# A change to a kernel

A Trainium2 kernel in raw Bass. Each change is traced through the code before it is run; then its result is given, and at the end why.

## The inputs

The reference program's inputs, by name, type and shape:

~~~text
x: float32 [6250, 128]
src: int32 [206250]
dst: int32 [206250]
edge_attr_128: float32 [206250, 128]
edge_attr_128_n2: float32 [206250, 128]
L0_gnn_W_lin: float32 [128, 128]
L0_gnn_W_gcn: float32 [128, 128]
L0_gnn_b_gcn: float32 [128]
L0_gnn_gamma: float32 [128]
L0_gnn_beta: float32 [128]
L1_gnn_Wq: float32 [128, 128]
L1_gnn_bq: float32 [128]
L1_gnn_Wk: float32 [128, 128]
L1_gnn_bk: float32 [128]
L1_gnn_Wv: float32 [128, 128]
L1_gnn_bv: float32 [128]
L1_gnn_Wo: float32 [128, 128]
L1_gnn_bo: float32 [128]
~~~

## The kernel

This version passes the check below. Parts that the changes do not touch are left out, as marked.

~~~python
from contextlib import ExitStack
import concourse.bass as bass
from concourse import mybir
F32 = mybir.dt.float32
I32 = mybir.dt.int32
BF16 = mybir.dt.bfloat16
F16 = mybir.dt.float16
ALU = mybir.AluOpType
ACT = mybir.ActivationFunctionType
AX_X = mybir.AxisListType.X
P = 128
D = 128
# ... lines 13 to 18 left out
TILES = -(-N // P)
NT = TILES + TILES % 2
SN = P // HEADS
PARTS = P // SN
STILES = -(-N // SN)
W = E // P
TAIL = E - W * P
USED = W + 1
# ... lines 27 to 31 left out
SGC = 3
SGE = SGC * P
VW = D + 1
# ... lines 35 to 38 left out
PAD_KEY = P * P - 1
# ... lines 40 to 50 left out
STREAMS = 8
KRING = 3
STEPS = -(-USED // STREAMS)
SHORT = STREAMS - (USED - (STEPS - 1) * STREAMS)
# ... lines 55 to 57 left out
HIS, LOS = 14, 16
# ... lines 59 to 66 left out
GROUPS_T = P // GN
QUADS = HC // 4
QUADS_T = GROUPS_T // 4
HOTS_T = GROUPS_T // HC
# ... lines 71 to 73 left out
HG = 6
HM, HN = HG * HIS, HG * LOS
# ... lines 76 to 83 left out
PART_USUAL = (5, 3)
USUAL = sum(PART_USUAL)
REST = sum(PART_EXTRA) - USUAL
UNITS = 2 * STILES + USUAL
# ... lines 88 to 91 left out
OTHERS = 2
TURNS = 3
POOL_STEPS = (110, 136)
SENT_BY = ((0, 0), (56, 38), (STEPS, 114))
# ... lines 96 to 98 left out
BATCH_T, GSTS = 10, 4
# ... lines 100 to 102 left out
assert USED <= COLS and COLS % (2 * SC) == 0 and COLS % HC == 0 and HOT_STEPS == 2 * NT + 1 and PAD_KEY // P >= TILES
assert TILES < KW and 4 * GW <= 512 and GROUPS_T % HC == 0 and HOTS_K % 2 == 0 and 2 * KW_NODES >= 8 + 7 and N // 8 * 8 <= N < P * P
assert (STEPS - POOL_STEPS[1]) * ROWS_EVERY <= STILES and STILES % 2 == 0 and GW % 2 == 0
# ... lines 106 to 110 left out
assert HIS * LOS >= STILES and HIS % 2 == 0 and HM <= P and HALF_TILES * 2 == STILES and all(n % 2 == 0 and n <= 1024 for n in PART_EXTRA) and REST % XRING == 0
def stream(s):
    return s * (STEPS - 1) + max(s - SHORT, 0), STEPS - (s < SHORT)
def need(eng, sem, count):
    if not isinstance(count, int) or count > 0:
        eng.wait_ge(sem, count)
# ... lines 117 to 137 left out
        at[0], engines=[engine], min_val=0, max_val=at[1],
# ... lines 139 to 149 left out
def column(ap, shape):
    return ap.rearrange("p (t a) -> p t a", a=1).to_broadcast(shape)
def row_of(ap, shape):
    return ap.rearrange("p (a d) -> p a d", a=1).to_broadcast(shape)
def in_pairs(ap, n):
    return ap.rearrange("p c (a w) -> p c a w", a=1).to_broadcast([P, ap.shape[1], n // 2, 2])
# ... lines 156 to 159 left out
def load(nc, m, sp):
    dst, src = m["keys"]["dst"], m["keys"]["src"]
    for turn, (t, k, shift, loaded) in enumerate(((m["raw"]["src"], src, 0, "src_loaded"), (m["next"], dst, 1, "keys_loaded"))):
# ... lines 163 to 165 left out
    load_key(m, sp, "dst", m["raw"]["dst"], "keys_loaded")
# ... lines 167 to 170 left out
    for n in ("b_gcn", "gamma", "beta", "bo"):
        sp.dma_start(m["w"][n][:, :], m["arg"][n].rearrange("(a d) -> a d", a=1).to_broadcast([P, D])).then_inc(m["w_loaded"], 16)
    load_x(m, sp)
    for end, pads in zip(PART_ENDS, PART_PADS):
        for j in range(pads // P):
            sp.dma_start(in_partitions(m["table_s"][end + j * P:end + j * P + P, :]), m["pad_rows"][:, :, :]).then_inc(m["pads_stored"], 16)
# ... lines 177 to 184 left out
def constants(nc, m, pool):
    c = Chain(pool, m["pool_chain"])
    pool.memset(m["raw"]["src"][:, :], PAD_KEY).then_inc(m["paddings"], 1)
    for t in ("iota_l", "ruler"):
        last = pool.iota(m[t][:, :], [[1, m[t].shape[1]]], base=0, channel_multiplier=0, allow_small_or_imprecise_dtypes=True)
    last.then_inc(m["consts"], 1)
    for t in (m["raw"]["dst"], m["next"]):
        pool.memset(t[:, :], PAD_KEY)
# ... lines 193 to 195 left out
    pool.memset(m["pad_rows"][:, :, KEY_AT:KEY_AT + 1], float(PAD_KEY))
# ... lines 197 to 199 left out
    for t in ("iota_n", "iota_s"):
        pool.iota(m[t][:, :], [[1, m[t].shape[1]]], base=0, channel_multiplier=0, allow_small_or_imprecise_dtypes=True)
    pool.iota(m["iota_h"][:, :], [[0, HEADS], [1, SN]], base=0, channel_multiplier=0, allow_small_or_imprecise_dtypes=True)
    c(pool.memset(m["same"][:, :, :], 1.0))
    c(pool.affine_select(out=m["same"][:, :, :], in_=m["same"][:, :, :], compare_op=ALU.is_ge, fill=0.0, base=0,
                         pattern=[[0, STREAMS // 2], [-HIS, HG]], channel_multiplier=1))
    pool.affine_select(out=m["same"][:, :, :], in_=m["same"][:, :, :], compare_op=ALU.is_ge, fill=0.0, base=HIS - 1,
                       pattern=[[0, STREAMS // 2], [HIS, HG]], channel_multiplier=-1)
# ... lines 208 to 217 left out
    c(pool.memset(m["out_b"][:, :], 0.0))
# ... lines 219 to 228 left out
    for first, n, wide in ((0, GROUPS_T, GN), (GROUPS_T, P // 8, 8)):
        part = m["members"][:, first:first + n]
        c(pool.affine_select(out=part, in_=part, compare_op=ALU.is_ge, fill=0.0, base=0, pattern=[[-wide, n]], channel_multiplier=1))
        c(pool.affine_select(out=part, in_=part, compare_op=ALU.is_ge, fill=0.0, base=wide - 1, pattern=[[wide, n]], channel_multiplier=-1))
    c(pool.affine_select(out=m["out_b"][:, :], in_=m["out_b"][:, :], compare_op=ALU.not_equal, fill=-BIG, base=0,
# ... lines 234 to 243 left out
def tile_groups(dve, c, totals, gc, base, ng, ngi, first, end):
    c(dve.tensor_scalar(ng, totals, float(gc * P - 1), None, ALU.add))
# ... lines 246 to 248 left out
    c(dve.tensor_scalar(ng, ng, float(-(-2 ** 13 // gc)), None, ALU.mult))
# ... lines 250 to 255 left out
    c(dve.tensor_tensor_scan(end, ng, first, 0.0, ALU.add, ALU.add))
    c(dve.tensor_tensor(first, end, ng, ALU.subtract))
def source_counts(nc, m, dve, c):
    whole, tiles = m["whole"], m["tiles"]
    c(dve.tensor_scalar(whole, m["raw"]["src"][:, :], SN_BITS + LO_BITS, None, ALU.arith_shift_right))
    for w in range(2):
        last = dve.tensor_copy(m["his"][:, :, w], whole)
    c(last)
    c(dve.tensor_scalar(whole, m["raw"]["src"][:, :], SN_BITS, None, ALU.arith_shift_right))
    c(dve.tensor_copy(tiles, whole))
    c(dve.tensor_scalar(whole, whole, LOS - 1, None, ALU.bitwise_and))
# ... lines 267 to 278 stand in the diff
        need(dve, m["src_hot_read"], q - 1)
        for hot_n, key, wide in (("hot_hi", "his", HIS), ("hot_lo", "los", LOS)):
            last = dve.tensor_tensor(m[hot_n][k][:, 0:n, :].rearrange("p c (l w) -> p c l w", w=2),
                                     m["iota_l"][:, 0:wide].rearrange("p (a l w) -> p a l w", a=1, w=2).to_broadcast([P, n, wide // 2, 2]),
                                     in_pairs(m[key][:, first:first + n, :], wide), ALU.is_equal)
        last.then_inc(m["src_hot"], 1)
    dve.wait_ge(m["consts"], 2)
    c(dve.tensor_reduce(m["delta"][:, :], m["ident"][0:HM, 0:HM].rearrange("p (c h) -> p h c", h=HIS), AX_X, ALU.add))
    half = STREAMS // 2
    for part in range(2):
        for h in range(2):
            dve.wait_ge(m["src_hot_read"], half * (h + 1))
# ... lines 291 to 300 stand in the diff
def tile_hots(m, dve, i):
    dve.tensor_tensor(m["among"][i % AMONG].rearrange("p (s t w) -> p s t w", s=STREAMS, w=2),
                      m["ruler"][:, :].rearrange("p (a t w) -> p a t w", a=1, w=2).to_broadcast([P, STREAMS, STILES // 2, 2]),
                      in_pairs(m["keys_t"][:, i, :, :], STILES), ALU.is_equal).then_inc(m["hot_ready"], 1)
def part_base(m, dve, c, part):
    n, base = STILES, (m["row_base"], m["second_base"])[part]
    total, start, end = (m[t][:, part, :] for t in ("cnt_s", "start_s", "end_s"))
    c(dve.memset(base[:, 0, :], 0.0))
    for q in range(STREAMS):
        at = q % 2 * HIS * LOS
        c(dve.tensor_tensor(base[:, q + 1, :] if q < STREAMS - 1 else total, base[:, q, :],
                            m["bank"][part * STREAMS // 2 + q // 2][:, at:at + n], ALU.add))
    c(dve.memset(end, 0.0))
    c(dve.tensor_tensor_scan(start, total, end, 0.0, ALU.add, ALU.add))
    c(dve.tensor_tensor(start, start, total, ALU.subtract))
    if part:
# ... lines 317 to 322 stand in the diff
        last = dve.tensor_copy(m["second_row"][one, :], m["second_base"][one, :, :].rearrange("p s t -> p (s t)")[:, b * LANES_BANK:(b + 1) * LANES_BANK])
    last.then_inc(m["row_base_ready"], 1)
    dve.wait_ge(m["row_base_ready"], 2)
def count_sources(nc, m, pe):
    half = STREAMS // 2
    for q in range(STREAMS):
        _, n = stream(q)
        k, at = q % 2, q % half * HN
        pe.wait_ge(m["src_hot"], q + 1)
        for part, (begin, end) in enumerate(((0, FIRST_STEPS), (FIRST_STEPS, n))):
            for g in range(begin, end, HG):
                j = min(HG, end - g)
                last = pe.matmul(m["bank"][part * 2 + q // half][0:j * HIS, at:at + j * LOS], m["hot_hi"][k][:, g:g + j, :].rearrange("p c h -> p (c h)"),
# ... lines 336 to 346 stand in the diff
    for k, n in enumerate(("Wk", "Wv", "W_lin")):
        last = pe.transpose(m["bank"][4][:, k * D:(k + 1) * D], m["w"][n][:, :], m["ident"][:, :])
    last.then_inc(m["w_transposed"], 1)
    pe.wait_ge(m["wT_ready"], 1)
    pe.matmul(m["bank"][5][:, 0:D], m["w_linT"][:, :], m["w"]["W_gcn"][:, :], start=True, stop=True).then_inc(m["w12_summed"], 1)
    pe.wait_ge(m["scaled_q"], 2)
    pe.matmul(m["bank"][6][:, :], m["wvT"][:, :], m["wo_heads"][:, :, :].rearrange("p h d -> p (h d)"), start=True, stop=True)
# ... lines 354 to 356 left out
def group_lists(nc, m, dve, c, part, stage):
    n, groups_in, base = STILES, PART_EXTRA[part], float(PART_BASE[part])
    total, start, end = (m[t][:, part, :] for t in ("cnt_s", "start_s", "end_s"))
    first, adj, step = (m[t][part] for t in ("first_s", "adj_s", "step_s"))
    steps_s, of_tile, past, at_f = (m[t][part] for t in ("steps_s", "of_tile_s", "past_s", "at_sf"))
    if stage == 0:
        dve.wait_ge(m["row_base_ready"], 2)
        at = part * (UNITS - STILES)
        c(dve.tensor_scalar(m["at_si"][:, at:at + n], start, float(PART_ENDS[part]), None, ALU.min))
        tile_groups(dve, c, total, SGC, base, step, m["ngi"][:, 0:n], first, end)
        c(dve.scalar_tensor_tensor(out=adj, in0=first, scalar=-float(SGE), in1=start, op0=ALU.mult, op1=ALU.add))
# ... lines 368 to 370 left out
        for k in range(2):
            half = slice(k * HALF_TILES, (k + 1) * HALF_TILES)
            for values, to in ((end, 0), (step, 1)):
                c(dve.scalar_tensor_tensor(out=m["tot_s"][part], in0=values[:, half], scalar=1.0, in1=m["ident"][:, 0:HALF_TILES], op0=ALU.mult, op1=ALU.mult,
                                           accum_out=of_tile[:, k, to:to + 1]))
            c(dve.tensor_scalar(steps_s[:, k, :], m["ones"][:, :], of_tile[:, k, 1:2], None, ALU.mult))
        c(dve.tensor_scalar(past[:, 0, :], m["iota_s"][:, 0:groups_in], of_tile[:, 0, 0:1], None, ALU.is_ge))
        dve.tensor_scalar(past[:, 1, :], m["iota_s"][:, 0:groups_in], of_tile[:, 1, 0:1], m["before"][:, HALF_TILES - 1:HALF_TILES], ALU.is_ge,
                          ALU.mult).then_inc(m["steps_s_ready"], 1)
    if stage == 1:
        dve.wait_ge(m["steps_s_ready"], part + 1)
        c(dve.tensor_scalar(at_f, m["iota_s"][:, 0:groups_in], float(SGE), adj[:, 0:1], ALU.mult, ALU.add))
        dve.wait_ge(m["lists_summed"], part + 1)
        usual, half = PART_USUAL[part], groups_in // 2
        before, rest = part * PART_USUAL[0], USUAL + part * (PART_EXTRA[0] - PART_USUAL[0])
        for h in range(2):
            at = slice(h * half, (h + 1) * half)
            c(dve.tensor_tensor(at_f[:, at], at_f[:, at], m["bank"][6 + h][:, 0:half], ALU.add))
            for begin, end_, to in ((0, usual, before), (usual, groups_in, rest)):
                i, j = max(begin, h * half), min(end_, (h + 1) * half)
                if i < j:
                    to = slice(to + i - begin, to + j - begin)
                    c(dve.tensor_copy(m["tile_si"][:, to], m["bank"][4 + h][:, i - h * half:j - h * half]))
                    c(dve.tensor_scalar(m["node_s"][:, to], m["bank"][4 + h][:, i - h * half:j - h * half], float(SN), None, ALU.mult))
        for begin, end_, to in ((0, usual, before), (usual, groups_in, rest)):
            to += STILES if to < USUAL else UNITS - USUAL
            c(dve.tensor_scalar(m["at_si"][:, to:to + end_ - begin], at_f[:, begin:end_], float(PART_ENDS[part]), None, ALU.min))
        dve.tensor_scalar(m["many_s"][:, part:part + 1], m["end_s"][:, part, n - 1:n], float(usual), None, ALU.is_gt).then_inc(m["lists_read"], 1)
        if part:
# ... lines 400 to 440 left out
def columns(i):
    return STREAMS if i < STEPS - 1 else STREAMS - SHORT
def sent_before(i):
    return sum(16 * columns(j) for j in range(i % KRING, min(i, STEPS), KRING))
def load_numbers(m, sp, i):
    u, first = i % KRING, STREAMS - columns(i)
    sp.dma_start(m["ring"][:, u, first:STREAMS, KEY_AT:KEY_AT + 1], m["sources"][:, i, first:STREAMS].rearrange("p (s a) -> p s a", a=1),
                 allow_slow_non_contiguous=True).then_inc(m["rows_loaded"][u], 16)
def load_rows(m, eng, i, loaded):
    rows, u = m["kv"][0:P * W, :].rearrange("(p j) w -> p j w", j=W), i % KRING
    need(eng, m["rows_sent"][u], sent_before(i))
    if i < STEPS - 1:
        for first, end in ((0, SHORT), (SHORT, STREAMS)):
            at, n = stream(first)
            eng.dma_start(m["ring"][:, u, first:end, 0:2 * D], rows[:, at + i:at + i + (end - first - 1) * n + 1:n, :]).then_inc(loaded[u], 16)
    else:
        at, n = stream(SHORT)
        eng.dma_start(m["ring"][:, u, SHORT:STREAMS - 1, 0:2 * D], rows[:, at + i:at + i + (STREAMS - SHORT - 2) * n + 1:n, :]).then_inc(loaded[u], 16)
        eng.dma_start(m["ring"][0:TAIL, u, STREAMS - 1, 0:2 * D], m["kv"][P * W:E, :]).then_inc(loaded[u], 16)
def scatter_rows(m, pool, i, paced):
    u, first = i % KRING, STREAMS - columns(i)
    for j in (i + 1,) if LATE <= i + 1 < STEPS else ():
        v, at = j % KRING, STREAMS - columns(j)
        need(pool, m["rows_sent"][v], sent_before(j))
        pool.tensor_copy(m["ring"][:, v, at:STREAMS, KEY_AT:KEY_AT + 1], m["sources"][:, j, at:STREAMS].rearrange("p (s a) -> p s a", a=1)).then_inc(m["keys_ready"], 1)
# ... lines 466 to 471 left out
    for k in range(first, STREAMS):
        n = TAIL if i == STEPS - 1 and k == STREAMS - 1 else P
# ... lines 474 to 476 left out
        pool.indirect_dma_start(out=m["table_s"], out_offset=bass.IndirectOffsetOnAxis(ap=m["place"][0:n, i, k:k + 1], axis=0),
                                in_=m["ring"][0:n, u, k, :], in_offset=None).then_inc(m["rows_sent"][u], 16)
def scatter_stage(nc, m):
    SORT_LISTS, LN, DEGREES, DEG_RATE, FEATURES = 6, 9, 16, 4, 17
# ... lines 481 to 484 left out
    def share(i, first, end, n):
        at = [min(max((j - first) * n // (end - first), 0), n) for j in (i, i + 1)]
        return range(at[0], at[1])
    def hots(i):
        return share(i, FIRST_HOT, STEPS - 1, HOTS)
    def degree_batches(i):
        return range(min(max((i - DEGREES) * DEG_RATE, 0), HOT_STEPS), min(max((i + 1 - DEGREES) * DEG_RATE, 0), HOT_STEPS))
    def early(of, i):
        return range(of(i).start, max(of(i).start, of(i).stop - 2))
    def late(of, i):
        return range(early(of, i - 1).stop, of(i).start) if i > 0 else range(0)
# ... lines 496 to 501 left out
    def key_step(b):
        return next(i for i in range(STEPS) if max(HOTS_K * b - HOTS_K // 2, 0) in hots(i))
# ... lines 504 to 512 left out
    halves = (slice(0, NT // 2), slice(NT // 2, NT))
# ... lines 514 to 585 left out
    def gpsimd(pool):
        pool.memset(m["ring"][:, :, :, ONE_AT:], 1.0).then_inc(m["ones_ready"], 1)
# ... lines 588 to 599 left out
    def vector(dve):
        c = Chain(dve, m["dve_chain"], m["chain_at"])
        one, two, three = m["temps"]
        dst, src = m["raw"]["dst"], m["raw"]["src"]
# ... lines 604 to 606 left out
        def rank(i):
            if i < STEPS - 1:
                hot(i + 1)
            for h in range(2):
# ... lines 611 to 613 left out
                if h == 0:
                    dve.tensor_tensor(m["products"][:, h, :, :].rearrange("p (b s) t -> p b (s t)", b=RANK_BANKS // 2), m["banks"][:, at, 0:LANES_BANK],
                                      m["among"][i % AMONG].rearrange("p (b x) -> p b x", b=RANK_BANKS)[:, at, :], ALU.mult).then_inc(m["selected"], 1)
# ... lines 617 to 647 left out
        def normal(i):
            shape = [P, NT // 2, D]
# ... lines 650 to 661 left out
            if i == LN + 6:
                dve.tensor_scalar(m["var"][:, :], m["stat"][:, :], 1.0 / D, EPS, ALU.mult, ALU.add).then_inc(m["sqrt_asked"], 1)
# ... lines 664 to 676 left out
        def starts(i):
# ... lines 678 to 681 left out
            if i == STARTS:
# ... lines 683 to 697 left out
                dve.scalar_tensor_tensor(out=junk[0:n, GROUPS_T:], in0=flat[0:n, 128 + GROUPS_T:128 + GROUPS_T + P // 8], scalar=float(P),
                                         in1=m["whole_eights"][0:n, :], op0=ALU.is_lt, op1=ALU.mult, accum_out=m["flag_in"][0:n, 2:3]).then_inc(m["flag_in_ready"], 1)
# ... lines 700 to 703 left out
        def split(i):
            shape = [P, NT // 2, D]
            for h, at in enumerate(halves):
                if i == SPLIT + h:
                    if h == 0:
                        dve.wait_ge(m["hw_read"], NT)
                    dve.tensor_tensor(m["acc"][:, at, :], m["acc"][:, at, :], column(m["dinv"][:, at], shape), ALU.mult).then_inc(m["scaled"], 1)
# ... lines 711 to 728 left out
        def add_up(t):
            dve.wait_ge(m["tile_summed"], t + 1)
            dve.tensor_reduce(m["acc"][:, t, :], m["bank"][6 + t % 2][:, 0:3 * D].rearrange("p (k d) -> p d k", k=3), AX_X, ALU.add).then_inc(m["tile_added"], 1)
# ... lines 732 to 751 left out
    def tensor(pe):
# ... lines 753 to 773 left out
        def group_sums(i):
            part = i - SORT_LISTS - 2
            if part in (0, 1):
                half = PART_EXTRA[part] // 2
                pe.wait_ge(m["steps_s_ready"], part + 1)
# ... lines 779 to 806 left out
        def start_sums(i):
            if i == DEGREES_END:
                pe.wait_ge(m["hw_read"], NT)
                pe.wait_ge(m["deg_ready"], 1)
                n, wide = NT, GROUPS_T + P // 8
                pe.matmul(flat[:, 0:n], m["below"][:, :], m["cnt"][:, 0:n], start=True, stop=True)
                pe.matmul(flat[:, 64:64 + n], m["ones"][:, :], m["cnt"][:, 0:n], start=False, stop=True, skip_group_check=True)
                pe.matmul(flat[0:TILES, 128:128 + wide], m["cnt"][:, 0:TILES], m["members"][:, :], start=False, stop=True, skip_group_check=True).then_inc(m["sums_d"], 1)
            if i == STARTS:
                pe.wait_ge(m["flag_in_ready"], 1)
                pe.matmul(flat[0:1, 256:259], m["ones"][:, 0:1], m["flag_in"][:, :], start=False, stop=True, skip_group_check=True).then_inc(m["flags_summed"], 1)
        def groups(j):
            b = keys_before(j)
            if b is not None:
# ... lines 821 to 823 left out
                for k in range(2):
                    last = pe.matmul(m["bank"][4 + e % 2][:, k * P:(k + 1) * P], m["key_rows"][:, b % KEY_RING, k:2 * P:2], m["ident_h"][:, :], start=(k == 0), stop=True,
                                     skip_group_check=True)
# ... lines 827 to 829 left out
            for x in range(QUADS):
                e = quad_event(j, x)
                need(pe, m["group_read"], e - 1)
                for g in range(4):
                    last = pe.matmul(m["bank"][4 + e % 2][:, g * GW:(g + 1) * GW], m["hot_l"][:, k, x * 4 + g, :], m["hot_w"][:, k, x * 4 + g, :], start=(g == 0), stop=True,
                                     skip_group_check=True)
# ... lines 836 to 839 left out
        def tile(t, quarter):
            out = m["bank"][6 + t % 2][:, 0:3 * D]
            first, end = (TILES * q // HOTS_T for q in (quarter, quarter + 1))
# ... lines 843 to 890 left out
def one_hot(dve, out, iota, keys, first_node, shape, compare=ALU.is_equal):
# ... lines 892 to 897 left out
def general_stage(nc, m):
# ... lines 899 to 921 left out
    def gpsimd(pool):
        pool.wait_ge(m["flags_ready"], 1)
        with pool.If(out_of_order(m, pool) > 0):
            pool.wait_ge(m["tile_added"], TILES)
            pool.memset(m["raw"]["dst"][:, :], PAD_KEY).then_inc(m["padded_d"], 1)
            pool.memset(m["empty"][:, :, 0:1], 0)
            pool.memset(m["empty"][:, :, 1:2], PAD_KEY).then_inc(m["padded_d"], 1)
            pool.wait_ge(m["g_ready"], 1)
            pool.memset(m["mask"][:, :].bitcast(I32), PAD_KEY).then_inc(m["padded_d"], 1)
# ... lines 931 to 941 left out
    def vector(dve):
        with dve.If(out_of_order(m, dve) > 0):
# ... lines 944 to 954 left out
            c(dve.tensor_scalar(cum.bitcast(I32), m["raw"]["dst"][:, :], P_BITS, None, ALU.arith_shift_right))
            c(dve.tensor_copy(m["square"][:, :], cum.bitcast(I32)))
            n = TILES
            ng, first, end = (m[t][:, 0:n] for t in ("ng", "first_d", "end"))
# ... lines 959 to 966 left out
            dve.tensor_scalar(m["past"][:, :], m["iota_d"][:, :], m["of_tile"][:, 0:1], m["before"][:, n - 1:n], ALU.is_ge,
                              ALU.mult).then_inc(m["past_ready"], 1)
# ... lines 969 to 972 left out
            with dve.Fori(0, TILES) as b:
# ... lines 974 to 977 left out
                dve.tensor_tensor(cum, cum, mask, ALU.mult).then_inc(m["placed_d"], 1)
# ... lines 979 to 986 left out
            tiles = {}
# ... lines 988 to 1032 left out
def nodes_stage(nc, m):
    def part(b):
# ... lines 1035 to 1038 left out
    def sync(sp):
        sp.wait_ge(m["tile_summed"], TILES)
        for k, (first, end) in enumerate(((0, BATCH_T), (BATCH_T, X_OVERWRITTEN))):
            sp.dma_start(m["xres"][:, first:end, :], node_tiles(m["x"][first * P:end * P, :])).then_inc(m["x_again_loaded"][k], 16)
# ... lines 1043 to 1045 left out
    def vector(dve):
        c = Chain(dve, m["dve_chain"], m["chain_at"])
        shape = [P, BATCH_T, D]
        def row(n):
            return row_of(m["w"][n][:, :], shape)
        def normal(b, stage):
# ... lines 1052 to 1054 left out
            def variance(squares, turn):
                c(dve.tensor_reduce(stat, squares, AX_X, ALU.add))
                dve.tensor_scalar(m["var"][:, at], stat, 1.0 / D, EPS, ALU.mult, ALU.add).then_inc(m["sqrt_asked"], 1)
# ... lines 1058 to 1079 left out
            if stage == 5:
                c(dve.tensor_reduce(stat, x, AX_X, ALU.add))
                c(dve.tensor_scalar(mean, stat, 1.0 / D, None, ALU.mult))
                c(dve.tensor_tensor(work, x, column(mean, shape), ALU.subtract))
            if stage == 6:
                c(dve.tensor_tensor(acc, work, work, ALU.mult))
# ... lines 1086 to 1089 left out
        def queries(t):
# ... lines 1091 to 1093 left out
            for h in range(HEADS):
                last = dve.tensor_scalar(m["qm"][:, u, :, h, :], m["bank"][2 + u][:, 0:P].rearrange("d (q n) -> d q n", q=PARTS),
                                         m["w"]["bq"][:, 0:1], m["qscale"][:, h:h + 1], ALU.add, ALU.mult)
# ... lines 1097 to 1115 left out
    def scalar(act):
        def root(b, which):
            act.wait_ge(m["sqrt_asked"], 2 + 2 * b + which)
            nc.scalar.activation(m["std"][:, part(b)], m["var"][:, part(b)], ACT.Sqrt).then_inc(m["sqrt_done"], 1)
# ... lines 1120 to 1145 left out
        def residual(b):
            act.wait_ge(m["x_ready"], b + 1)
            act.dma_start(node_tiles(m["x_dram"])[:, part(b), :], m["xres"][:, part(b), :]).then_inc(m["x_stored"], 16)
# ... lines 1149 to 1159 left out
        for which in range(2):
# ... lines 1161 to 1182 left out
    def tensor(pe):
# ... lines 1184 to 1187 left out
        def query(t):
            pe.wait_ge(m["h2T_ready"], t + 1)
            need(pe, m["q_ready"][t % 2], t // 2)
            pe.matmul(m["bank"][6][:, t * HEADS:(t + 1) * HEADS], m["hT"][:, t % 2, :], m["bias_q"][:, :], start=True, stop=True, skip_group_check=True)
# ... lines 1192 to 1201 left out
        pe.matmul(m["bank"][7][:, P:P + HEADS], m["hT"][:, 0, :], m["key_bias"][:, :], start=True, stop=True, skip_group_check=True)
        pe.matmul(m["bank"][7][:, P + HEADS:P + HEADS + 1], m["hT"][:, 1, :], m["w"]["bq"][:, 0:1], start=True, stop=True, skip_group_check=True).then_inc(m["w12_summed"], 1)
# ... lines 1204 to 1214 left out
def unit(n):
    if n < STILES:
        return "first", n, 2
    return ("extra", n - STILES, 1) if n < STILES + USUAL else ("last", n - STILES - USUAL, 1)
# ... lines 1219 to 1228 left out
def turns(n):
    keys = (("keys", n + 1),) if n + 1 < UNITS else ()
    weights = (("weights", n - 1),) if n > 0 else ()
    return weights + keys if unit(n)[0] == "first" else keys + weights
def summed_after(n):
    if unit(n)[0] == "first":
        return range(max(n - 1, 0), n)
    return range(n - 2, n - 1) if n > STILES else range(0)
def turn_numbers():
# ... lines 1238 to 1241 left out
    at, numbers = 0, {}
    for kind, n in order:
        numbers[kind, n] = at
        at += unit(n)[2]
    return numbers
def layer1_stage(nc, m):
# ... lines 1248 to 1250 left out
    def ring(n, size):
        return n % size
    def of_scores(n):
        at = 1024 * (n % 2) if unit(n)[0] == "first" else 512 * (n % 2)
        return scores[:, at:at + unit(n)[2] * SGE]
    def of_sums(n):
        return sums if unit(n)[0] == "first" or n % 2 == 0 else m["bank"][6]
    def halves(n):
        return [((groups_before(n) + h) % 2) for h in range(unit(n)[2])]
    def sync(sp):
        def rows(n):
            kind, t, wide = unit(n)
            at, = registers(nc, mybir.EngineType.SP, (m["at_si"][0:1, n:n + 1], PART_ENDS[0 if kind == "first" else 1]))
            u, k = slot(n), groups_before(n)
            if k + wide > SLOTS:
                sp.wait_ge(m["l1_summed"], unit_of(k + wide - 1 - SLOTS) + 1)
            sp.dma_start(m["kv_rows"][:, u:u + wide, :, :].rearrange("p u c w -> p (u c) w"),
                         in_partitions(m["table_s"][bass.ds(at, wide * SGE), :])).then_inc(m["l1_loaded"][u], 16)
        def matrices(n):
            kind, t, wide = unit(n)
            u = ring(n, GSLOTS)
            if kind == "extra":
                t, = registers(nc, mybir.EngineType.SP, (m["tile_si"][0:1, t:t + 1], STILES - 1))
            need(sp, m["scored"], n - (GSLOTS - 1))
            source = m["G_dram"][bass.ds(t * P, P), :] if kind == "extra" else m["G_dram"][t * P:(t + 1) * P, :]
            sp.dma_start(m["G"][:, u, :], source).then_inc(m["G_loaded"][u], 16)
        for u in range(KRING):
            sp.wait_ge(m["rows_sent"][u], sent_before(FIRST_STEPS + (u - FIRST_STEPS) % KRING))
        for v in range(GSTS):
# ... lines 1280 to 1286 stand in the diff
            matrices(n)
            if n == STILES + USUAL:
                sp.dma_start(m["x_again"][:, :, :], node_tiles(m["x_dram"])).then_inc(m["x_reloaded"], 16)
        with sp.If(sp.value_load(m["used_i"][0:1, 0:1], min_val=0, max_val=2) > 0):
            sp.wait_ge(m["l1_summed"], UNITS)
            def rest(i, u, r):
                at, = registers(nc, mybir.EngineType.SP, (m["at_si"][0:1, bass.ds(i + UNITS, 1)], PART_ENDS[1]))
                t, = registers(nc, mybir.EngineType.SP, (m["tile_si"][0:1, bass.ds(i + USUAL, 1)], STILES - 1))
                apart(m, sp, m["l1_summed"], i + UNITS - (XRING - 1))
                sp.dma_start(m["kv_rows"][:, u, :, :], in_partitions(m["table_s"][bass.ds(at, SGE), :])).then_inc(m["l1_loaded"][u], 16)
                apart(m, sp, m["scored"], i + UNITS - (XRING - 1))
                sp.dma_start(m["G"][:, u, :], m["G_dram"][bass.ds(t * P, P), :]).then_inc(m["G_loaded"][u], 16)
            steps(sp, rest, 0, REST // XRING, XRING)
    def gpsimd(pool):
        for i in range(POOL_STEPS[1], STEPS):
            scatter_rows(m, pool, i, ("l1_summed", ROWS_EVERY, POOL_STEPS[1]))
# ... lines 1303 to 1314 stand in the diff
            for first in range(0, wide * SGE, 4 * P):
                end = min(first + 4 * P, wide * SGE)
                last = pe.matmul(out[:, first:end], m["G"][:, ring(n, GSLOTS), :], keys[:, first:end], start=False, stop=True, skip_group_check=True)
            last.then_inc(m["scored"], 1)
        def keys(n):
            pe.wait_ge(m["l1_loaded"][slot(n)], 16 * loads_of(n))
            for h in range(unit(n)[2]):
                e = number["keys", n] + h
                need(pe, m["copied"], e - (TURNS - 1))
# ... lines 1324 to 1329 stand in the diff
                e = number["weights", n] + h
                need(pe, m["copied"], e - (TURNS - 1))
                for j in range(SGC):
                    last = pe.transpose(turned[e % TURNS][:, j * P:(j + 1) * P], m["ex"][:, of, j * P:(j + 1) * P], m["ident"][:, :])
                last.then_inc(m["turned"], 1)
        def add_up(n):
            need(pe, m["l1_added"], n if n <= STILES else n - 1)
            wide, out = unit(n)[2], of_sums(n)[:, 0:VW]
            for h, of in enumerate(halves(n)):
                pe.wait_ge(m["copied"], number["weights", n] + h + 1)
                for j in range(SGC):
                    last = pe.matmul(out, m["exT"][:, of, j * P:(j + 1) * P], m["kv_rows"][:, slot(n) + h, j, D:D + VW],
                                     start=(h == 0 and j == 0), stop=(h == wide - 1 and j == SGC - 1))
            last.then_inc(m["l1_summed"], 1)
        pe.wait_ge(m["G_ready"], NT)
        keys(0)
        for n in range(UNITS):
            score(n)
            for kind, i in turns(n):
                if kind == "keys":
# ... lines 1350 to 1355 stand in the diff
        add_up(UNITS - 2)
        add_up(UNITS - 1)
        with pe.If(pe.value_load(m["used_i"][0:1, 0:1], min_val=0, max_val=2) > 0):
            pe.wait_ge(m["l1_added"], UNITS)
            rest_on_tensor(m, pe)
    def scalar(act):
        def keys(n):
            for h, of in enumerate(halves(n)):
# ... lines 1364 to 1366 left out
                nc.scalar.copy(m["kT"][:, of, :], turned[e % TURNS][:, 0:SGE]).then_inc(m["copied"], 1)
        def weights(n):
            for h, of in enumerate(halves(n)):
# ... lines 1370 to 1372 left out
                nc.scalar.copy(m["exT"][:, of, :], turned[e % TURNS][:, 0:SGE]).then_inc(m["copied"], 1)
        def exponentials(n):
            of, wide = halves(n)[0], unit(n)[2]
            u = ring(n, COLUMNS)
            act.wait_ge(m["max_ready"], n + 1)
            if unit(n)[0] != "first":
                need(act, m["l1_added"], n - (COLUMNS - 1))
                nc.scalar.activation(m["decay"][:, u:u + 1], m["drop"][:, u:u + 1], ACT.Exp).then_inc(m["decay_ready"], 1)
            nc.scalar.activation(m["ex"][:, :, :].rearrange("p h e -> p (h e)")[:, of * SGE:(of + wide) * SGE], of_scores(n), ACT.Exp,
                                 bias=m["shift"][:, u:u + 1]).then_inc(m["exp_ready"], 1)
# ... lines 1383 to 1393 left out
    def vector(dve):
        def hot(n):
            kind, t, wide = unit(n)
            dve.wait_ge(m["l1_loaded"][slot(n)], 16 * loads_of(n))
            need(dve, m["scored"], n - (OTHERS - 1))
            first = m["node_s"][:, t:t + 1] if kind == "extra" else float(t * SN)
            chunks = wide * SGC
            one_hot(dve, m["others"][:, ring(n, OTHERS), 0:chunks, :], row_of(m["iota_h"][:, :], [P, 1, P]),
                    m["kv_rows"][:, slot(n):slot(n) + wide, :, KEY_AT:KEY_AT + 1].rearrange("p u c a -> p (u c) a"),
                    first, [P, chunks, P], ALU.not_equal).then_inc(m["l1_hot"], 1)
        def maxima(n):
            kind, t, wide = unit(n)
            u = ring(n, COLUMNS)
# ... lines 1407 to 1409 left out
            dve.tensor_reduce(gmax, of_scores(n), AX_X, ALU.max).then_inc(m["reduced"], 1)
            if kind == "extra":
                c, mx = m["shifts"][:, bass.ds(tiles[t], 1)], m["mx"][:, 0, bass.ds(tiles[t], 1)]
            else:
                c, mx = m["shifts"][:, t:t + 1], m["mx"][:, 0, t:t + 1]
            need(dve, m["exp_ready"], n - (COLUMNS - 1))
# ... lines 1416 to 1433 left out
        def add(n):
            kind, t, wide = unit(n)
# ... lines 1436 to 1440 left out
            u = ring(n, COLUMNS)
            dve.wait_ge(m["decay_ready"], n - STILES + 1)
            dve.wait_ge(m["l1_added"], n)
            agg = m["agg"][:, bass.ds(tiles[t], 1), :] if kind == "extra" else m["agg"][:, t:t + 1, :]
            dve.scalar_tensor_tensor(out=agg, in0=agg, scalar=m["decay"][:, u:u + 1], in1=total, op0=ALU.mult, op1=ALU.add).then_inc(m["l1_added"], 1)
# ... lines 1446 to 1448 left out
        tiles = registers(nc, mybir.EngineType.DVE, (m["tile_si"][0:1, 0:USUAL], STILES - 1))
        hot(0)
        hot(1)
        for n in range(UNITS):
            maxima(n)
            if unit(n)[0] == "first":
# ... lines 1455 to 1471 left out
def rest_on_tensor(m, pe):
    trK, scores, trE, sums = m["bank"][0:2], m["bank"][2:4], m["bank"][4:6], m["bank"][6:8]
    def score(i, u, r):
        k = u % 2
        pe.wait_ge(m["l1_hot"], i + 1 + UNITS)
        pe.wait_ge(m["exp_ready"], i - 1 + UNITS)
        for j in range(SGC):
            pe.matmul(scores[k][:, j * P:(j + 1) * P], m["others"][:, k, j, :], m["out_b"][:, :], start=(j == 0), stop=False, skip_group_check=True)
        pe.wait_ge(m["xkT_ready"], i + 1)
        pe.wait_ge(m["G_loaded"][u], r * 16 + 16 * (UNITS // GSLOTS + 1))
        pe.matmul(scores[k][:, 0:SGE], m["G"][:, u, :], m["kT"][:, k, :], start=False, stop=True, skip_group_check=True).then_inc(m["scored"], 1)
    def keys(i, u, r):
        pe.wait_ge(m["l1_loaded"][u], r * 16 + 16 * (LOADS[u] + 1))
        need(pe, m["xkT_ready"], i - 1)
        for j in range(SGC):
            last = pe.transpose(trK[u % 2][:, j * P:(j + 1) * P], m["kv_rows"][:, u, j, 0:D], m["ident"][:, :])
        last.then_inc(m["xk_transposed"], 1)
    def weights(i, u):
        pe.wait_ge(m["exp_ready"], i + 1 + UNITS)
        need(pe, m["xeT_ready"], i - 1)
        for j in range(SGC):
            last = pe.transpose(trE[u % 2][:, j * P:(j + 1) * P], m["ex"][:, u % 2, j * P:(j + 1) * P], m["ident"][:, :])
        last.then_inc(m["xe_transposed"], 1)
    def add_up(i, u):
        pe.wait_ge(m["xeT_ready"], i + 1)
        pe.wait_ge(m["l1_added"], i - 1 + UNITS)
        for j in range(SGC):
            last = pe.matmul(sums[u % 2][:, 0:VW], m["exT"][:, u % 2, j * P:(j + 1) * P], m["kv_rows"][:, u, j, D:D + VW],
                             start=(j == 0), stop=(j == SGC - 1))
# ... lines 1501 to 1514 left out
def rest_on_scalar(nc, m, act):
# ... lines 1516 to 1524 left out
    def exponentials(i, u):
# ... lines 1526 to 1529 left out
        nc.scalar.activation(m["ex"][:, u % 2, :], scores[u % 2][:, 0:SGE], ACT.Exp, bias=m["shift"][:, u:u + 1]).then_inc(m["exp_ready"], 1)
# ... lines 1531 to 1539 left out
def rest_on_vector(nc, m, dve):
    scores, sums = m["bank"][2:4], m["bank"][6:8]
    tiles = {}
    def hot(i, u, r):
        dve.wait_ge(m["l1_loaded"][u], r * 16 + 16 * (LOADS[u] + 1))
        dve.wait_ge(m["scored"], i - 1 + UNITS)
        one_hot(dve, m["others"][:, u % 2, 0:SGC, :], row_of(m["iota_h"][:, :], [P, 1, P]), m["kv_rows"][:, u, :, KEY_AT:KEY_AT + 1],
                m["node_s"][:, bass.ds(i + USUAL, 1)], [P, SGC, P], ALU.not_equal).then_inc(m["l1_hot"], 1)
    def maxima(i, u, t):
        at = slice(u, u + 1)
        dve.wait_ge(m["exp_ready"], i - (XRING - 1) + UNITS)
        apart(m, dve, m["scored"], i + 1 + UNITS)
        dve.tensor_reduce(m["gmax"][:, at], scores[u % 2][:, 0:SGE], AX_X, ALU.max).then_inc(m["reduced"], 1)
# ... lines 1553 to 1563 left out
    def add(i, u, t):
# ... lines 1565 to 1568 left out
        dve.scalar_tensor_tensor(out=agg, in0=agg, scalar=m["decay"][:, u:u + 1], in1=row_of(sums[u % 2][:, 0:VW], [P, 1, VW]),
                                 op0=ALU.mult, op1=ALU.add).then_inc(m["l1_added"], 1)
# ... lines 1571 to 1586 left out
def output_stage(nc, m):
# ... lines 1588 to 1594 left out
    def vector(dve):
# ... lines 1596 to 1602 left out
        def own(i, u):
            need(dve, m["a_transposed"], i - 1)
            dve.tensor_tensor(m["y"][:, u, :, :], m["agg"][:, bass.ds(i * PARTS, PARTS), 0:D],
                              column(m["rl"][:, bass.ds(i * PARTS, PARTS)], [P, PARTS, D]), ALU.mult).then_inc(m["y_ready"], 1)
# ... lines 1607 to 1609 left out
            dve.scalar_tensor_tensor(out=xr, in0=row_of(m["bvo"][:, :], [P, 1, D]), scalar=m["has"][:, bass.ds(i, 1)], in1=xr,
                                     op0=ALU.mult, op1=ALU.add).then_inc(m["bias_added"], 1)
# ... lines 1612 to 1645 left out
    def sync(sp):
        third = TILES // 3
        for first, end in ((0, third), (third, 2 * third), (2 * third, N // P)):
            sp.wait_ge(m["o_added"], end)
            sp.dma_start(node_tiles(m["out"][first * P:end * P, :]), m["x_again"][:, first:end, :]).then_inc(m["out_stored"], 16)
# ... lines 1651 to 1708 left out
def gnn_kernel(nc, x, src, dst, kv, W_lin, W_gcn, b_gcn, gamma, beta, Wq, bq, Wk, bk, Wv, bv, Wo, bo, out):
# ... lines 1710 to 1718 left out
    with ExitStack() as whole:
        def place(stack, name, shape, dt=F32):
# ... lines 1721 to 1727 left out
        for name, shape, dt in (
                ("ident", [P, P], F32), ("ones", [P, P], F32), ("iota_n", [P, P], F32), ("iota_h", [P, P], F32), ("headmask", [P, HEADS], F32),
                ("out_b", [P, P], BF16), ("wvo", [P, HEADS * D], F32), ("bvo", [P, D], F32), ("used_i", [P, 1], I32),
                ("wkT", [P, D], F32), ("hT", [P, 2, P], F32),
                ("at_si", [P, UNITS + REST], I32), ("tile_si", [P, USUAL + REST], I32), ("node_s", [P, USUAL + REST], F32),
                ("ring", [P, KRING, STREAMS, ROW], F32), ("sources", [P, STEPS, STREAMS], F32), ("place", [P, STEPS, STREAMS], I32)):
# ... lines 1734 to 1736 left out
        with ExitStack() as front:
# ... lines 1738 to 1742 left out
            with ExitStack() as sorting:
# ... lines 1744 to 1759 left out
                ring = m["ring"][:, :, :, :].rearrange("p u c w -> p (u c w)")
# ... lines 1761 to 1879 left out
~~~

## The check

Each version is built for the chip and then run in the instruction-level simulator with its race detector on. The run must end, and the outputs must be finite and agree with the reference within bounds. A version can fail by a data race, a semaphore race, a deadlock, NaN or inf, wrong values, a read of memory that it has not written, or a refusal by the build. The simulator fills memory that was never written with NaN and refuses most reads of bytes that still belong to an earlier tile. The race detector takes semaphore waits and drains, with what follows from them, as order. Queue order serves between TensorE's matmuls and transposes, except in the row-tile case below; on another engine it does not order a compute instruction's write after an earlier compute instruction's read, whatever the distance. It also counts as data races, when nothing orders them, two engines on one PSUM bank and 32-partition quadrant, reads included; two matmuls from different row tiles of one tiling mode into one bank and quadrant; and two Pool instructions in which different Q7 cores both read or both write the same 16 partitions, the cores being counted from each operand's start partition. A wait on an engine's compute instruction covers its earlier compute instructions. Most reads of SBUF or PSUM bytes last written under another tensor's name are refused, padding included.

## Change 1, to the kernel above

~~~diff
--- before.py
+++ after.py
@@ -267,12 +267,6 @@
     for w in range(2):
         last = dve.tensor_copy(m["los"][:, :, w], whole)
     c(last)
-    c(dve.memset(m["keys_t"][:, STEPS - 1, :, :], float(PAD_KEY)))
-    for first, end in ((0, SHORT), (SHORT, STREAMS)):
-        at, n = stream(first)
-        for w in range(2):
-            dve.tensor_copy(m["keys_t"][:, 0:n, first:end, w], tiles[:, at:at + (end - first) * n].rearrange("p (s i) -> p i s", i=n))
-        dve.tensor_copy(m["sources"][:, 0:n, first:end], m["raw"]["src"][:, at:at + (end - first) * n].rearrange("p (s i) -> p i s", i=n))
     for q in range(STREAMS):
         first, n = stream(q)
         k = q % 2
@@ -291,10 +285,18 @@
             c(dve.tensor_tensor(m["own"][:, part * 2 + h, :, :, :].rearrange("p s c l -> p (s c) l"),
                                 m["bank"][part * 2 + h][0:HM, 0:half * HN].rearrange("p (x l) -> p x l", l=LOS),
                                 column(m["same"][0:HM, :, :].rearrange("p s c -> p (s c)"), [HM, half * HG, LOS]), ALU.mult))
-    c(dve.tensor_reduce(m["own_lo"][:, :, :], m["own"][:, :, :, :, :].rearrange("p h s c l -> p (h s) l c"), AX_X, ALU.add))
-    shape = [HM, 2 * STREAMS, HIS, LOS]
-    dve.tensor_tensor(m["spread"][:, :, :, :], m["own_lo"][:, :, :].rearrange("p s (a l) -> p s a l", a=1).to_broadcast(shape),
-                      m["delta"][:, :].rearrange("p (a h b) -> p a h b", a=1, b=1).to_broadcast(shape), ALU.mult).then_inc(m["spread_ready"], 1)
+    shape = [HM, STREAMS, HIS, LOS]
+    for part in range(2):
+        of = slice(part * STREAMS, (part + 1) * STREAMS)
+        c(dve.tensor_reduce(m["own_lo"][:, of, :], m["own"][:, 2 * part:2 * part + 2, :, :, :].rearrange("p h s c l -> p (h s) l c"), AX_X, ALU.add))
+        dve.tensor_tensor(m["spread"][:, of, :, :], m["own_lo"][:, of, :].rearrange("p s (a l) -> p s a l", a=1).to_broadcast(shape),
+                          m["delta"][:, :].rearrange("p (a h b) -> p a h b", a=1, b=1).to_broadcast(shape), ALU.mult).then_inc(m["spread_ready"], 1)
+    for first, end in ((0, SHORT), (SHORT, STREAMS)):
+        at, n = stream(first)
+        for w in range(2):
+            dve.tensor_copy(m["keys_t"][:, 0:n, first:end, w], tiles[:, at:at + (end - first) * n].rearrange("p (s i) -> p i s", i=n))
+        dve.tensor_copy(m["sources"][:, 0:n, first:end], m["raw"]["src"][:, at:at + (end - first) * n].rearrange("p (s i) -> p i s", i=n))
+    c(dve.memset(m["keys_t"][:, STEPS - 1, :, :], float(PAD_KEY)))
     tile_hots(m, dve, 0)
     dve.wait_ge(m["src_counted"], 1)
     part_base(m, dve, c, 0).then_inc(m["row_base_ready"], 1)
@@ -317,6 +319,7 @@
         c(dve.tensor_scalar(start, start, float(PART_ROWS[1]), None, ALU.add))
     return dve.tensor_tensor(base[:, :, :], base[:, :, :], row_of(start, [P, STREAMS, n]), ALU.add)
 def second_rows(m, dve, c):
+    dve.wait_ge(m["src_counted"], 2)
     c(part_base(m, dve, c, 1))
     for b in range(RANK_BANKS):
         one = slice(P // RANK_BANKS * b, P // RANK_BANKS * b + 1)
@@ -336,11 +339,12 @@
                                  m["hot_lo"][k][:, g:g + j, :].rearrange("p c l -> p (c l)"), start=(q % half == 0 and g == begin), stop=True, skip_group_check=True)
         last.then_inc(m["src_hot_read"], 1)
 def spread_sums(nc, m, pe):
-    pe.wait_ge(m["spread_ready"], 1)
     for q in range(0, 2 * STREAMS, 2):
+        pe.wait_ge(m["spread_ready"], q // STREAMS + 1)
         last = pe.matmul(m["bank"][q // 2][:, 0:2 * HIS * LOS], m["ones"][0:HM, :], m["spread"][:, q:q + 2, :, :].rearrange("p s h l -> p (s h l)"),
                          start=True, stop=True)
-    last.then_inc(m["src_counted"], 1)
+        if q + 2 in (STREAMS, 2 * STREAMS):
+            last.then_inc(m["src_counted"], 1)
     pe.wait_ge(m["row_base_ready"], 1)
 def prepare_weights(nc, m, pe):
     pe.wait_ge(m["w_loaded"], 16 * LOADS_W)
@@ -1280,7 +1284,7 @@
             sp.wait_ge(m["G_stored"][v], len(range(v, NT, GSTS)) * 16)
         sp.wait_ge(m["x_stored"], NT // BATCH_T * 16)
         for n in range(UNITS):
-            if n == STILES:
+            if n == STILES + PART_USUAL[0]:
                 for i in range(STEPS, STEPS + KRING):
                     sp.wait_ge(m["rows_sent"][i % KRING], sent_before(i))
             rows(n)
@@ -1303,12 +1307,16 @@
             if POOL_STEPS[1] < i < STEPS - KRING + 1:
                 load_rows(m, pool, i + KRING - 1, m["late_loaded"])
     def tensor(pe):
+        def masks(n):
+            out = of_scores(n)
+            pe.wait_ge(m["l1_hot"], n + 1)
+            need(pe, m["exp_ready"], n - 1)
+            for j in range(unit(n)[2] * SGC):
+                pe.matmul(out[:, j * P:(j + 1) * P], m["others"][:, ring(n, OTHERS), j, :], m["out_b"][:, :], start=(j % 4 == 0), stop=False, skip_group_check=True)
         def score(n):
             out, wide = of_scores(n), unit(n)[2]
-            pe.wait_ge(m["l1_hot"], n + 1)
-            need(pe, m["exp_ready"], n - 1)
-            for j in range(wide * SGC):
-                pe.matmul(out[:, j * P:(j + 1) * P], m["others"][:, ring(n, OTHERS), j, :], m["out_b"][:, :], start=(j % 4 == 0), stop=False, skip_group_check=True)
+            if n == 0:
+                masks(n)
             pe.wait_ge(m["copied"], number["keys", n] + wide)
             pe.wait_ge(m["G_loaded"][ring(n, GSLOTS)], 16 * (n // GSLOTS + 1))
             keys = m["kT"][:, :, :].rearrange("p h e -> p (h e)")[:, halves(n)[0] * SGE:(halves(n)[0] + wide) * SGE]
@@ -1324,6 +1332,8 @@
                 for j in range(SGC):
                     last = pe.transpose(turned[e % TURNS][:, j * P:(j + 1) * P], m["kv_rows"][:, slot(n) + h, j, 0:D], m["ident"][:, :])
                 last.then_inc(m["turned"], 1)
+                if h == 0 and n > 0 and unit(n)[0] == "first":
+                    masks(n)
         def weights(n):
             pe.wait_ge(m["exp_ready"], n + 1)
             for h, of in enumerate(halves(n)):
@@ -1350,6 +1360,8 @@
                     keys(i)
                 else:
                     weights(i)
+            if n + 1 < UNITS and unit(n + 1)[0] != "first":
+                masks(n + 1)
             for i in summed_after(n):
                 add_up(i)
         weights(UNITS - 1)
~~~

### Trace

**Step 1. The hunks in order.**
- `source_counts`, first hunk: removes the `keys_t` memset of step `STEPS - 1`, the `keys_t` copies and the `sources` copies from before the one-hot loop.
- `source_counts`, second hunk: splits `own_lo`/`spread` by part, so `spread_ready` is incremented twice. The removed block is re-inserted afterwards, copies first and `c(dve.memset(...))` last.
- `second_rows`: adds a wait for `src_counted` 2.
- `spread_sums`: waits `spread_ready` 1 or 2 by half, and increments `src_counted` after q = 6 and q = 14 (banks 0 to 3, then 4 to 7).
- SP in layer 1: the wait for the late `rows_sent` moves from unit `STILES` to `STILES + 5`.
- PE in layer 1: a new `masks(n)` is issued earlier than `score(n)`, from `score(0)`, from `keys(n)` and at the loop end.

**Step 2. The removed block and its wait.** The old text ran `c(dve.memset(m["keys_t"][:, STEPS - 1, :, :], ...))` first. The chain wait ordered the fill before the copies that overwrite part of it. Later chain waits covered the unchained copies before `tile_hots(m, dve, 0)` read them. The read side closes.

**Step 3. Do the copies and the fill overlap?** `stream(s)` gives `n = STEPS - (s < SHORT)`. For `(first, end) = (0, SHORT)`, n is `STEPS - 1`, so steps 0 to `STEPS - 2` are written and the fill does not touch them. For `(SHORT, STREAMS)`, n is `STEPS`, so `m["keys_t"][:, 0:n, first:end, w]` includes step `STEPS - 1`. The fill covers step `STEPS - 1` for all eight streams. The overlap is streams SHORT to 7, both w, all partitions.

Are these columns real? `columns(STEPS - 1)` is `STREAMS - SHORT`. `load_rows` and `scatter_rows` move exactly those streams in the last step, with TAIL rows in stream 7. They hold real edges.

**Step 4. Is the overlapping pair of writes ordered?** The last two `keys_t` copies (w = 0 and 1) are bare `dve.tensor_copy` calls. After them come one bare copy into `sources` and then the memset. The chain's wait in `c(...)` comes after the memset. The previous chain wait is on `own_lo` of part 1, before the copies. Nothing waits on the copies before the memset is issued.

The Trainium skill's VectorE page warns that the DRAIN between two DVE operations is not a visibility fence and that an operation that is not held starts earlier. The detector takes semaphore waits and drains as order and, between compute instructions of one engine, exempts only TensorE queue order, except in the row-tile case. Two DVE writes to the same bytes therefore have no edge. The check names the write-after-read case explicitly and not write-after-write, which leaves a little doubt.

**Step 5. What if queue order did hold there?** The fill would land last and replace real tile keys with `PAD_KEY`. `tile_hots(i = STEPS - 1)` compares `ruler` with those keys. `PAD_KEY` is `P * P - 1`, far above the tile range, so `among` is all zero for those streams. `rank` multiplies by `among`. The sum that forms `place` is not printed, but every masked product is zero, so no edge gets its own row from it. Many edges of the last step would then share a destination, and the `indirect_dma_start` calls for different k have no printed wait between them. Values are damaged at least, and unordered DRAM writes to one row are probable. Either way this version does not compute the right table.

**Step 6. Split of `own_lo` and the banks.** Could PE overwrite banks 0 to 3 before DVE has read all the counts? The `own` loop over both parts, with `c`, precedes the first `spread_ready`, so the reads are complete. PE then writes banks 0 to 3 and signals `src_counted` 1. DVE `part_base` part 0 reads `bank[0 + q // 2]`, which are banks 0 to 3, while PE writes 4 to 7. The banks are disjoint. Part 1 reads 4 to 7 only after `src_counted` 2, which the new wait supplies. `own_lo` slices are disjoint and chained before `spread`. No fault here. The call site of `prepare_weights` is left out.

**Step 7. Later readers of `sources`.** SP's `load_numbers` and Pool's copy read `sources`. The waits before their early uses are left out, so whether they still follow the moved copies cannot be decided.

**Step 8. The SP wait.** Units `STILES` to `STILES + 4` are extra units of part 0, because `before = part * PART_USUAL[0]`. Their `at_si` is clamped to `PART_ENDS[0]`, and part 0 rows come from steps already awaited by `sent_before(FIRST_STEPS + ...)`. From `STILES + 5` part 1 is read, behind the wait. Its soundness rests on part 0 being closed by `FIRST_STEPS`, which the unchanged "first" units also use.

**Step 9. `masks` by hand.** Unit 0 is masked in `score(0)`. Iteration 0 runs `keys(1)`, whose h = 0 turn runs `masks(1)`: it needs `l1_hot` 2, from `hot(1)`, which precedes the DVE loop; the `exp_ready` need is 0. A middle first unit n is masked in iteration n - 1: `exp_ready` n - 1 covers unit n - 2, the earlier user of columns `1024 * (n % 2)`. `hot(n)` needs `scored` n - 1, and `score(n - 1)` has already been issued.

At n = `STILES` (even), columns 0 to 383 lie in bank 4. The still-live unit `STILES - 1` uses banks 6 and 7. For later units `weights(n - 1)` has already waited `exp_ready` n before `masks(n + 1)`. The last is `masks(UNITS - 1)` at iteration `UNITS - 2`. Every unit is masked once before its `stop=True` matmul. No cycle appears in the printed lines; the placement of `hot(n + 2)` among DVE's adds is left out.

**Step 10. Weighing.** The certain defect is the relocated memset: it writes bytes that unwaited DVE copies have just written, and it also destroys the keys of the last step. The unordered pair occurs early, before any scatter or output. A data race on `keys_t` is therefore the forecast first failure. If the detector accepts DVE write-after-write by queue order, the lost keys lead to colliding scatter rows or wrong values later.

Verdict before the run: it fails with a data race (chance of passing: 4 in 100).

### Result

The version failed with a data race.

~~~text
RaceCondition: Single-core race (core 0)
WRITE(keys_t) without proper synchronization with prior op WRITE(keys_t) which is DVE instruction #37, but this WRITE is only synchronized with DVE instructions through #32.
Prior Instruction I-224 : DVE TensorCopy out=[dt.bfloat16@keys_t_set+8:[[3232, 128], [16, 202], [2, 4]]] in=[dt.float32@parts_set+4036:[[9600, 128], [1, 202], [202, 4]]] 
Current Instruction I-227 : DVE Memset out=[dt.bfloat16@keys_t_set+3216:[[3232, 128], [1, 16]]] mode=Const constant=18048  update:S[dve_chain]++1
~~~

## Trying a fix

Steps 3 and 4 found it: I-224 (DVE #37) is the w = 0 copy for streams SHORT onward, I-227 the fill, synchronized only through #32. The repair must make the writes disjoint; narrowing the fill also saves the keys and keeps its closing wait for `tile_hots`.

~~~diff
--- before.py
+++ after.py
@@ -297,5 +297,5 @@
             dve.tensor_copy(m["keys_t"][:, 0:n, first:end, w], tiles[:, at:at + (end - first) * n].rearrange("p (s i) -> p i s", i=n))
         dve.tensor_copy(m["sources"][:, 0:n, first:end], m["raw"]["src"][:, at:at + (end - first) * n].rearrange("p (s i) -> p i s", i=n))
-    c(dve.memset(m["keys_t"][:, STEPS - 1, :, :], float(PAD_KEY)))
+    c(dve.memset(m["keys_t"][:, STEPS - 1, 0:SHORT, :], float(PAD_KEY)))
     tile_hots(m, dve, 0)
     dve.wait_ge(m["src_counted"], 1)
~~~

The fill now touches only streams 0 to SHORT - 1 of the last step, which no copy writes, and the copies supply the rest. Its chain wait still covers every copy before `tile_hots`. No count or space changes. What remains is what the first fault hid: left-out waits of readers of `sources`, the left-out place of `hot` in the DVE loop, and the moved SP wait. These look sound from the printed lines, so passing is likely. Chance of passing: 77 in 100.

The patched version passed the check.

The pass confirms that disjoint writes remove the race and that the closing wait is enough for `tile_hots`. The patch cures the fault, adds no order and gives up no part of the change; the padded streams keep their fill. Disjoint writes were not the only repair, as the try's "must" suggests: the chained fill put back before the copies, as in the kernel before the change, would also order the writes, with a chain wait after the copies for `tile_hots`. No other printed place needs the same mend. The moved SP wait and the early `masks` passed only together with the rest, and the patched version was not run on a chip.

## Why change 1 failed

The rule comes from the check and the message: the detector takes semaphore waits and drains as order, and VectorE queue order does not order two writes to the same bytes. Before the change, the chained fill came first, so its wait stood between it and the copies that partly overwrite it.

A chip would be harmed. The Trainium skill calls VectorE's queue strict FIFO, so even in order the fill would land last and replace real last-step keys with the padding value (not run).

The trace in hindsight. The forecast was right. Steps 3 and 4 decided it, and both hold; the access patterns of the message give SHORT = 4 and `STEPS` = 202. The result settles the doubt in step 4 over write-after-write on VectorE: the detector reports it. Step 5's shared rows and colliding scatters rest on left-out lines and were not run; the loss of the keys follows from the printed code. Step 7 and parts of steps 6 and 9 also rest on left-out lines; the patched version keeps those changes and passes.

To carry over. When a fill and the copies that partly overwrite it are moved, check that the fill still comes first and that a semaphore wait or a drain, not VectorE queue order, stands between the two writes, or else that the fill leaves out the bytes that the copies write.
